# A change to a kernel

A Trainium2 kernel in raw Bass. Each change is traced through the code before it is run; then its result is given, and at the end why.

## The inputs

From the reference program:

~~~python
kernel_name = 'mk_gnn_resnorm_d1_gnn_r64_bde240'
_drawn_inputs = setup_inputs
def setup_inputs(seed: int=0):
    np.random.seed(seed)
    _w = jnp.asarray
    def _rec_inputs():
        import jax
        import jax.numpy as jnp
        _gk = jax.random.key(seed)
        x = -0.0005121 + 1.001 * jax.random.normal(jax.random.fold_in(_gk, 1), (100000, 64), jnp.float32)
        src = jax.random.randint(jax.random.fold_in(_gk, 2), (50000,), 0, 100000, jnp.int32)
        dst = jax.random.randint(jax.random.fold_in(_gk, 3), (50000,), 0, 100000, jnp.int32)
        _o = jnp.argsort(dst, stable=True)
        src = src[_o]
        dst = dst[_o]
        edge_attr_64 = -9.77346e-05 + 0.999888 * jax.random.normal(jax.random.fold_in(_gk, 12), (50000, 64), jnp.float32)
        return (x, src, dst, edge_attr_64)
    x, src, dst, edge_attr_64 = _rec_inputs()
    def _L0_gnn_setup():
        import jax, jax.numpy as jnp
        import numpy as np
        N_NODES = 50000
        N_EDGES = 12500
        D = 64
        H = 128
        key = jax.random.key(seed)
        ks = jax.random.split(key, 8)
        s = 0.05
        return {'nodes': jax.random.normal(ks[0], (N_NODES, D), jnp.float32), 'edges': jax.random.normal(ks[1], (N_EDGES, D), jnp.float32), 'We1': jax.random.normal(ks[2], (3 * D, H), jnp.float32) * s, 'be1': jnp.zeros((H,), jnp.float32), 'We2': jax.random.normal(ks[3], (H, D), jnp.float32) * s, 'be2': jnp.zeros((D,), jnp.float32), 'Wn1': jax.random.normal(ks[4], (2 * D, H), jnp.float32) * s, 'bn1': jnp.zeros((H,), jnp.float32), 'Wn2': jax.random.normal(ks[5], (H, D), jnp.float32) * s, 'bn2': jnp.zeros((D,), jnp.float32), 'senders': jax.random.randint(ks[6], (N_EDGES,), 0, N_NODES, jnp.int32), 'receivers': jax.random.randint(ks[7], (N_EDGES,), 0, N_NODES, jnp.int32)}
    _L0_gnn_all = _L0_gnn_setup()
    _L0_gnn_in = {k: v for k, v in _L0_gnn_all.items() if k in ('We1', 'be1', 'We2', 'be2', 'Wn1', 'bn1', 'Wn2', 'bn2')}
    del _L0_gnn_all
    return {'x': x, 'src': src, 'dst': dst, 'edge_attr_64': edge_attr_64, 'L0_gnn_We1': _L0_gnn_in['We1'], 'L0_gnn_be1': _L0_gnn_in['be1'], 'L0_gnn_We2': _L0_gnn_in['We2'], 'L0_gnn_be2': _L0_gnn_in['be2'], 'L0_gnn_Wn1': _L0_gnn_in['Wn1'], 'L0_gnn_bn1': _L0_gnn_in['bn1'], 'L0_gnn_Wn2': _L0_gnn_in['Wn2'], 'L0_gnn_bn2': _L0_gnn_in['bn2']}
def setup_inputs(seed=0):
    import zlib
    import numpy as np
    out = dict(_drawn_inputs(seed))
    spreads = {'L0_gnn_be1': (0.0, 0.8),
     'L0_gnn_be2': (0.0, 0.646),
     'L0_gnn_bn1': (0.0, 0.1),
     'L0_gnn_bn2': (0.0, 0.1)}
    factors = {'edge_attr_64': 3.648}
    for name, (base, spread) in spreads.items():
        noise = np.random.default_rng([zlib.crc32(name.encode()), seed]).standard_normal(out[name].shape)
        drawn = base * np.exp(spread * noise) if base else spread * noise
        out[name] = jnp.asarray(drawn.astype(out[name].dtype))
    for name, factor in factors.items():
        out[name] = (out[name] * factor).astype(out[name].dtype)
    return out
~~~

## The kernel

This version passes the check below. Parts that the changes do not touch are left out, as marked.

~~~python
from contextlib import ExitStack
import concourse.bass as bass
from concourse import mybir
P = 128
# ... lines 5 to 10 stand in the diff
ACT = mybir.ActivationFunctionType
U = 4
GROUP = U * P
EPS = 1e-5
def gnn_resnorm(nc, x, src, dst, edges, we1, be1, we2, be2, wn1, bn1, wn2, bn2, out):
    N, D = x.shape
    E = src.shape[0]
    H = we1.shape[1]
    REC = H + 2
    EG = -(-E // GROUP)
    ETAIL = (E - (EG - 1) * GROUP) // U
    NG = -(-N // GROUP)
    NTAIL = (N - (NG - 1) * GROUP) // U
    assert D == 64 and H == P and EG % 2 == 0 and NG % 2 == 0
    assert (EG - 1) * GROUP + ETAIL * U == E and (NG - 1) * GROUP + NTAIL * U == N
    EPAIRS, NPAIRS = EG // 2, NG // 2
    ODD = 64
    IDS = ODD + EPAIRS
    SPAN = 3
    XWIN = SPAN * P
    assert EPAIRS <= ODD and U * IDS <= 512 and N >= XWIN
# ... lines 32 to 34 left out
    HALF = 2 * GROUP
    BLOCKS = HALF // P
# ... lines 37 to 41 left out
    ECOLS = E // EROWS
    ROWB = 12
    HIGHS = (N - 1) // (PLAN * P) + 1
    assert HIGHS <= PLAN and ROWB <= PLAN and EROWS * ECOLS == E and N <= PLAN * PLAN * P and NPAIRS == EG and E + P <= EG * GROUP
# ... lines 46 to 52 stand in the diff
    assert ZCOLS * P * ZPARTS == (N + P) * H
    sums_flat = sums.rearrange("n d -> (n d)").rearrange("(p z c) -> p z c", p=P, z=ZPARTS)
    def rows(t, g, n, width):
        return t[bass.ds(g * GROUP, n * U), :].rearrange("(p u) d -> p (u d)", u=U)
    PADP = (EG * GROUP - E) // U
    with ExitStack() as ctx:
        def sb(name, shape, dt=F32):
            return ctx.enter_context(nc.sbuf_tensor(name, shape, dt))
        def ps(name, shape):
            return ctx.enter_context(nc.psum_tensor(name, shape, F32))
        def sem(name):
            return ctx.enter_context(nc.semaphore(name))
        zeros = sb("zeros", [P, ZCOLS])
        ident = sb("ident", [P, P])
        earlier = sb("earlier", [P, P])
        spare = sb("spare", [P, 1])
        before = sb("before", [PLAN, PLAN])
# ... lines 70 to 108 left out
        wn1_xx = sb("wn1_xx", [P, H])
        wn2_sb = sb("wn2_sb", [P, D])
        be1_c = sb("be1_c", [P, 1])
        bn1_c = sb("bn1_c", [P, 1])
        bn2_c = sb("bn2_c", [P, 1])
        end_ids = sb("end_ids", [P, EG, 2, U], I32)
        id_rows = sb("id_rows", [IDS, 2, GROUP], I32)
# ... lines 116 to 128 stand in the diff
        we1_rr_lo = sb("we1_rr_lo", [P, H], F32R)
        gather_ids = sb("gather_ids", [P, 2, 2, U], I32)
        edge_recv = sb("edge_recv", [P, 2, U, 2 * D])
        sender = sb("sender", [P, 2, U * D])
# ... lines 133 to 137 left out
        same = sb("same", [P, 2, P])
# ... lines 139 to 145 left out
        place = sb("place", [P, P])
        place_i = sb("place_i", [P, P], I32)
        half_base = sb("half_base", [P, BLOCKS])
        half_base_i = sb("half_base_i", [P, BLOCKS], I32)
# ... lines 150 to 156 stand in the diff
        sum_t = sb("sum_t", [P, U * P])
        stats = sb("stats", [P, 2 * U, 6])
        meanvar = sb("meanvar", [P, 2 * U, 2])
        std = sb("std", [P, 2 * U])
        rstd = sb("rstd", [P, 2 * U])
        res = sb("res", [P, 4, U * D])
# ... lines 163 to 165 left out
        ps_msg = ps("ps_msg", [P, 512])
        ps_node = ps("ps_node", [P, U * P])
        ps_nh2 = [ps(f"ps_nh{i}", [P, U * P]) for i in range(2)]
        ps_new = ps("ps_new", [P, 512])
        ps_ids = ps_s[:, 0:P]
        ps_sum = ps_msg[:, 0:H]
        ps_ends = (ps_nh2[1], ps_new)
        ps_under = ps_node[0:HIGHS, 0:PLAN + 1]
        ps_starts = ps_nh2[0][0:PLAN, 0:PLAN]
        ps_we2_t, ps_we2n, ps_be2n = ps_eh[0:D, 0:P], ps_eh[:, P:2 * P], ps_eh[:, 2 * P:3 * P]
        ps_faults = ps_new[0:1, 0:1]
# ... lines 177 to 219 left out
        more_first_in = sem("more_first_in")
        more_ids_in = sem("more_ids_in")
        ids_moved = sem("ids_moved")
        ids_turned = sem("ids_turned")
# ... lines 224 to 229 stand in the diff
        xwin_in = sem("xwin_in")
        rel_in = sem("rel_in")
        xhigh_made = sem("xhigh_made")
# ... lines 233 to 258 left out
        x_in = [sem(f"x_in{i}") for i in range(2)]
# ... lines 260 to 272 left out
        n_centered = sem("n_centered")
        n_normed = sem("n_normed")
        NWEIGHTS = 17
        block = ctx.enter_context(nc.Block())
        def pairs(eng, begin, end, step):
            step(begin)
            with eng.Fori(begin + 1, end - 1) as i:
                step(i)
            step(end - 1)
        def is_first(i):
            return isinstance(i, int) and i == 0
        def eparts(i, s):
            return ETAIL if isinstance(i, int) and 2 * i + s == EG - 1 else P
# ... lines 286 to 289 left out
        def is_tail(i, s):
            return isinstance(i, int) and 2 * i + s == EG - 1
        def cols(t, n):
            return t.rearrange("p (u r) -> p u r", u=U)[:, :, 0:n]
        def choose(eng, fast, general_path):
            eng.wait_ge(plan_ready, 1)
            faulty = eng.value_load(general[0:1, 0:1], min_val=0, max_val=1)
            with eng.If(faulty == 0):
                fast()
            with eng.Else():
                general_path()
        UNROLLED = 3
        LAST = (NPAIRS + 1 + LAG) // 2
        def fast_pairs(eng, step, ahead=0, behind=0):
            for i in range(UNROLLED + behind):
                step(i)
            with eng.Fori(UNROLLED + behind, EPAIRS - 1 - ahead) as i:
                step(i)
            for i in range(EPAIRS - 1 - ahead, LAST + 1):
                step(i)
        def has_edges(i):
            return not isinstance(i, int) or i < EPAIRS
        def has_half(i, s, off=0):
            return not isinstance(i, int) or 0 <= 2 * i + s - LAG + off < NPAIRS
        def half_is(i, s, h):
            return isinstance(i, int) and 2 * i + s - LAG == h
        def is_last(h):
# ... lines 317 to 334 stand in the diff
            first = (EG - 1) * GROUP
            return (t[first:first + TFULL * P, :].rearrange("(u p) d -> p u d", p=P),
                    t[first + TFULL * P:E, :])
        def store_rec(eng, i, s):
            g = 2 * i + s
            n = eparts(i, s)
            eng.wait_ge(dst_noted, g + 1)
            eng.wait_ge(rec_made, g + 1)
            if is_tail(i, s):
                full, rest = last_tile_rows(messages)
                eng.dma_start(full, rec[:, s, 0:TFULL, :]).then_inc(rec_out[s], 16)
                eng.dma_start(rest, rec[0:TREST, s, TFULL, :]).then_inc(rec_out[s], 16)
                return
            if by_tile(i, s):
                eng.dma_start(tile_rows(messages, g), rec[:, s, :, :]).then_inc(rec_out[s], 16)
                return
            eng.dma_start(rows(messages, g, n, REC), rec[0:n, s, :, :].rearrange("p u d -> p (u d)"))\
               .then_inc(rec_out[s], 16)
        @block.sync
        def _(sp):
# ... lines 355 to 359 left out
            for w, a in ((we1_er[:, :], we1[0:2 * D, :]), (we1_es[0:D, :], we1[0:D, :]),
# ... lines 361 to 363 left out
                         (wn1_xx[0:D, :], wn1[D:2 * D, :]), (wn1_xx[D:2 * D, :], wn1[D:2 * D, :]),
                         (wn2_sb[:, :], wn2), (be1_c[:, :], be1.rearrange("(h o) -> h o", o=1)),
# ... lines 366 to 369 left out
                sp.dma_start(w, a).then_inc(s_weights, 16)
            sp.wait_ge(pad_made, 2)
            sp.dma_start(messages[E:EG * GROUP, :].rearrange("(p u) d -> p u d", u=U), no_message[:, :, :])\
# ... lines 373 to 379 stand in the diff
                    min_val=0, max_val=N - XWIN, skip_runtime_bounds_check_because="they are kept under it")
                if not is_first(i):
                    sp.wait_ge(xhigh_made, i)
                    sp.wait_ge(xlow_made, i)
                    sp.sem_inc(sp_passed, 1)
                for u in range(U):
                    sp.dma_start(xwin[:, u, :, :].rearrange("p k d -> p (k d)"),
                                 x[bass.ds(base[u], XWIN), :].rearrange("(p k) d -> p (k d)", k=SPAN))\
                      .then_inc(xwin_in, 16)
            def load_places(i):
                if not is_first(i):
                    sp.wait_ge(pick_made, i)
                sp.dma_start(rel_b[:, :], rels[bass.ds(i, 1), :].to_broadcast([P, GROUP])).then_inc(rel_in, 16)
            sp.wait_ge(rels_out, 32)
# ... lines 394 to 405 left out
            def fast():
                def first_edges(h):
                    _, first = nc.values_load_multi_w_load_instructions(
                        starts_row[0:1, bass.ds(h * BLOCKS, BLOCKS)], engines=[mybir.EngineType.SP],
                        min_val=0, max_val=E, skip_runtime_bounds_check_because="they are counts of some of E edges")
                    return first
                def load_windows(h, first, slot, reused):
                    for w in range(2):
# ... lines 414 to 416 left out
                        for k in range(w * U, (w + 1) * U):
                            sp.dma_start(windows[:, slot, k, :], messages[bass.ds(first[k], BLOCK_EDGES), :])\
                              .then_inc(windows_in[slot], 16)
                def load_x(h, slot, reused):
                    if reused:
                        sp.wait_ge(n_turned, h - 1)
                    load_x_of_half(sp, h, slot)
                def step(i):
                    for s in range(2):
                        h = 2 * i + s - LAG
                        load_next = has_half(i, s, 1)
# ... lines 428 to 431 left out
                        if s == 0 and not (isinstance(i, int) and not 1 < i <= EPAIRS + 1):
                            sp.wait_ge(rec_out[1], 16 * (i - 1) + 16 * (isinstance(i, int) and i == EPAIRS + 1))
                            sp.sem_inc(sp_passed, 1)
                        elif s == 1 and not (isinstance(i, int) and not 0 < i <= EPAIRS):
# ... lines 436 to 445 left out
            def general_path():
# ... lines 447 to 452 left out
                pairs(sp, 0, EPAIRS, store_recs)
                for s in range(2):
                    sp.wait_ge(rec_out[s], 16 * EPAIRS + 16 * s)
                def load_rec(i):
                    for s in range(2):
# ... lines 458 to 462 left out
                        sp.dma_start(recin[0:n, s, :, :].rearrange("p u d -> p (u d)"), rows(messages, g, n, REC))\
                          .then_inc(rec_in[s], 16)
                pairs(sp, 0, EPAIRS, load_rec)
                sp.wait_ge(scattered, 16 * U * EG)
                def load_nodes(i, s):
                    h = 2 * i + s
                    if not is_first(i):
                        sp.wait_ge(n_hidden, 2 * h - 2)
# ... lines 471 to 477 stand in the diff
                    for s in range(2):
                        load_nodes(i + 1, s)
                for s in range(2):
                    load_nodes(NPAIRS // 2 - 1, s)
            choose(sp, fast, general_path)
        @block.gpsimd
        def _(pool):
            pool.memset(ident[:, :], 0.0).then_inc(s_const, 1)
# ... lines 486 to 488 left out
            pool.iota(limit[:, :], pattern=[[GROUP, PLAN // BLOCKS], [0, BLOCKS]],
                      base=KNOWN_GROUPS * GROUP - BLOCK_EDGES, channel_multiplier=PLAN // BLOCKS * GROUP)\
# ... lines 491 to 496 left out
            pool.affine_select(out=ident[:, :], in_=ident[:, :], compare_op=ALU.not_equal, fill=1.0,
# ... lines 498 to 503 left out
            def gather_group(i, s, receivers):
# ... lines 505 to 509 left out
                for u in range(U):
                    if receivers:
                        pool.indirect_dma_start(
                            out=edge_recv[:, s, u, D:2 * D], out_offset=None, in_=x,
                            in_offset=bass.IndirectOffsetOnAxis(ap=gather_ids[:, s, 1, u:u + 1], axis=0))\
                            .then_inc(gathered[s], 16)
                        pool.indirect_dma_start(
                            out=sender[:, s, u * D:(u + 1) * D], out_offset=None, in_=x,
                            in_offset=bass.IndirectOffsetOnAxis(ap=gather_ids[:, s, 0, u:u + 1], axis=0))\
                            .then_inc(gathered[s], 16)
                    else:
                        pool.indirect_dma_start(
                            out=edge_recv[:, s, u, D:2 * D], out_offset=None, in_=x,
                            in_offset=bass.IndirectOffsetOnAxis(ap=gather_ids[:, s, 0, u:u + 1], axis=0))\
# ... lines 524 to 527 left out
            def fast():
# ... lines 529 to 532 left out
                with pool.Fori(2, EPAIRS) as i:
                    gather(i)
            def general_path():
# ... lines 536 to 541 left out
                with pool.Fori(2, EPAIRS) as i:
                    gather(i)
                pool.wait_ge(s_zeroed, 16 * ZPARTS)
                def scatter(i):
                    for s in range(2):
                        n = eparts(i, s)
                        for u in range(U):
# ... lines 549 to 554 left out
                            pool.indirect_dma_start(
                                out=sums,
                                out_offset=bass.IndirectOffsetOnAxis(ap=row_id[0:n, u % 2:u % 2 + 1], axis=0),
                                in_=summed[0:n, u % 2, :], in_offset=None, compute_op=ALU.add)\
                                .then_inc(scattered, 16)
                pairs(pool, 0, EPAIRS, scatter)
            choose(pool, fast, general_path)
        @block.tensor
        def _(pe):
            def plan_count():
                pe.wait_ge(plan_onehots, 3)
                for k in range(ROWB):
                    mm = pe.matmul(ps_under, is_hi[:, k, :], under_lo[:, k, :], start=(k == 0), stop=(k == ROWB - 1))
                mm.then_inc(plan_counted, 1)
            def plan_sum():
                pe.wait_ge(plan_under, 1)
                pe.matmul(ps_starts, ident[0:PLAN, 0:PLAN], under[:, 0:PLAN], start=True, stop=False)
                pe.matmul(ps_starts, before[:, :], under[:, PLAN:PLAN + 1].to_broadcast([PLAN, PLAN]),
                          start=False, stop=True).then_inc(plan_summed, 1)
            def faults_sum():
                pe.wait_ge(faults_made, 3)
                for c in range(3):
                    mm = pe.matmul(ps_faults, faults[:, c:c + 1], ones[:, :], start=(c == 0), stop=(c == 2))
                mm.then_inc(faults_summed, 1)
            def stay_warm(bank, n):
                for k in range(n):
                    pe.matmul(bank[:, (k % U) * P:(k % U + 1) * P], ident[:, :], ident[:, :], start=True, stop=True)
# ... lines 582 to 585 left out
            for e in range(2):
                for u in range(U):
                    t = pe.transpose(ps_ends[e][:, u * IDS:(u + 1) * IDS],
                                     id_rows_f[:, e, :].rearrange("g (p u) -> g u p", u=U)[:, u, :],
                                     ident[0:IDS, 0:IDS])
            t.then_inc(ids_turned, 1)
            pe.wait_ge(s_weights, 16 * NWEIGHTS)
            pe.transpose(ps_we2_t, we2_sb[:, :], ident[:, :]).then_inc(we2_turned, 1)
            pe.wait_ge(we2_copied, 1)
            pe.matmul(ps_we2n, we2_t[:, :], wn1_a[:, :], start=True, stop=True)
            pe.matmul(ps_be2n, be2_c[:, :].to_broadcast([D, P]), wn1_a[:, :], start=True, stop=True).then_inc(we2_joined, 1)
            pe.wait_ge(we2_ready, 1)
            def turn_edges(i, s):
# ... lines 599 to 605 left out
                for u in range(U):
                    pe.transpose(ps_er[:, u * P:u * P + n], edge_recv[0:n, s, u, :], ident[0:n, 0:n])
                for v in range(2):
                    t = pe.transpose(ps_s[:, v * P:v * P + n], sender[0:n, s, v * P:(v + 1) * P], ident[0:n, 0:n])
# ... lines 610 to 620 left out
            def turn_senders(i):
# ... lines 622 to 625 left out
                for u in range(U):
                    t = pe.transpose(ps_er[:, u * P:(u + 1) * P], edge_recv[:, 1, u, :], ident[:, :])
# ... lines 628 to 637 left out
            def hide_edges(i, s):
# ... lines 639 to 649 left out
                for v in range(2):
                    for h in range(2):
                        mm = pe.matmul(eh_half(h)[:, v * P:(v + 1) * P], we1_ss[h * D:(h + 1) * D, :],
                                       sender_t[h * D:(h + 1) * D, s, v * P:(v + 1) * P],
                                       start=False, stop=(v == 1))
                mm.then_inc(e_hidden, 1)
            def message_edges(i, s):
# ... lines 657 to 661 left out
                for u in range(U):
                    mm = pe.matmul(ps_msg[0:n, u * H:(u + 1) * H], ehid[:, s, u * P:u * P + n], we2n[:, :],
                                   start=True, stop=True)
                mm.then_inc(e_msg, 1)
# ... lines 666 to 688 stand in the diff
                pe.wait_ge(n_summed, h + 1)
                if not first:
                    pe.wait_ge(n_centered, h)
                for u in range(U):
                    t = pe.transpose(ps_new[:, u * P:(u + 1) * P], sum_t[:, u * P:(u + 1) * P], ident[:, :])
# ... lines 694 to 703 left out
            def fast():
                def add_messages(h, slot, w):
                    for b in range(U):
                        mm = pe.matmul(ps_nh2[w][:, :].rearrange("p (u b r) -> p b u r", u=U, b=U)[:, b, :, :],
                                       windows[:, slot, U * w + b, 0:H],
                                       onehot[:, slot, U * w + b, :].rearrange("p (u r) -> p u r", u=U),
                                       start=False, stop=(b == U - 1))
                    mm.then_inc(n_hidden, 1)
                def turned_ahead(i, s):
                    return isinstance(i, int) and 1 < 2 * i + s <= LAG
# ... lines 714 to 721 left out
                def step(i):
                    for s in range(2):
                        h = 2 * i + s - LAG
                        first = half_is(i, s, 0)
                        edges_too, nodes_too = has_edges(i), has_half(i, s)
                        if is_first(i) and s == 0:
                            continue
# ... lines 729 to 735 stand in the diff
                        if edges_too and s == 0:
                            hide_edges(i, s)
                        elif edges_too:
                            hide_picked(i)
                        if nodes_too:
                            hide_x(h, 1 - s, first)
                        if has_half(i, s, -1):
# ... lines 743 to 748 left out
                        if turned_ahead(i + s, 1 - s):
                            if 2 * i + s == 3:
                                stay_warm(ps_new, 20)
                            turn_group(i + s, 1 - s)
                        if edges_too:
                            if has_half(i, s, -1):
                                pe.wait_ge(n_summed, h)
                            message_edges(i, s)
                        if has_half(i, s, -1):
                            turn_back(h - 1, half_is(i, s, 1))
                fast_pairs(pe, step, behind=1)
            def general_path():
# ... lines 761 to 764 left out
                pairs(pe, 0, EPAIRS, edge_groups)
                def sum_group(i):
                    for s in range(2):
                        n = eparts(i, s)
                        pe.wait_ge(rec_in[s], 16 * i + 16)
                        for u in range(U):
# ... lines 771 to 774 left out
                            pe.matmul(ps_ids[:, 0:n], recin[0:n, s, u, H:H + 1].to_broadcast([n, P]),
                                      ident[0:n, 0:n], start=True, stop=True).then_inc(ids_spread, 1)
# ... lines 777 to 780 left out
                                      start=True, stop=True).then_inc(sum_made, 1)
                pairs(pe, 0, EPAIRS, sum_group)
                pe.wait_ge(sum_copied, U * EG)
# ... lines 784 to 790 stand in the diff
                            for u in range(U):
                                mm = pe.matmul(ps_nh2[w][:, u * P:(u + 1) * P], aggt[:, 2 * s + w, u * H:(u + 1) * H],
                                               ident[:, :], start=False, stop=(u == U - 1))
                            mm.then_inc(n_hidden, 1)
# ... lines 795 to 798 left out
                pairs(pe, 0, NPAIRS // 2, node_halves)
            choose(pe, fast, general_path)
        @block.scalar
        def _(act):
            def stage_ids(g, s, use, before=None):
                if not is_first(use):
                    act.wait_ge(gathered[s], 2 * U * 16 * use + U * 16 * s if before is None else before)
                act.activation(gather_ids[:, s, :, :],
                               end_ids[:, bass.ds(g, 1), :, :].rearrange("p g e u -> p (g e) u"), ACT.Copy)\
                   .then_inc(ids_staged, 1)
            def load_rows(i, s):
# ... lines 810 to 821 left out
                act.dma_start(edge_recv[0:n, s, :, 0:D],
                             edges[bass.ds(g * GROUP, n * U), :].rearrange("(p u) d -> p u d", u=U))\
# ... lines 824 to 849 left out
            def stage_ahead(i, s):
                if not isinstance(i, int) or 2 * i + s + 3 < EG:
                    stage_ids(2 * i + s + 3, 1 - s, i + 1 + s)
            def stage_ahead_fast(i, s):
                if not isinstance(i, int) or 2 * i + s + 3 < EG:
# ... lines 855 to 864 left out
            def copy_nodes(h, slot, first):
# ... lines 866 to 869 left out
                act.activation(node_t[:, slot, :], ps_node[:, :], ACT.Copy).then_inc(node_copied, 1)
            def relu_nodes(h, w, first):
# ... lines 872 to 874 left out
                act.activation(nhid[:, w, :], ps_nh2[w][:, :], ACT.Relu, bias=bn1_c[:, 0:1]).then_inc(n_relu, 1)
            def store_half(h, slot):
                if is_last(h):
                    for w, n in ((0, P), (1, NTAIL)):
                        act.wait_ge(n_normed, h + w + 1)
                        act.dma_start(rows(out, 2 * h + w, n, D), res[0:n, 2 * slot + w, :]).then_inc(res_out[slot], 16)
                else:
                    act.wait_ge(n_normed, h + 1)
                    act.dma_start(rows_of_half(out, h), res[:, 2 * slot:2 * slot + 2, :]).then_inc(res_out[slot], 16)
            def root_nodes(h, first):
# ... lines 885 to 887 left out
                act.activation(std[:, :], meanvar[:, :, 1], ACT.Sqrt, bias=eps[:, 0:1]).then_inc(n_std, 1)
            for e, t in enumerate((src, dst)):
                act.dma_start(end_ids[:, 0, e, :], t[0:GROUP].rearrange("(p u) -> p u", u=U)).then_inc(first_ids_in, 16)
            with nc.allow_non_contiguous_dma(reason="ids of one group by tile"):
                for e, t in enumerate((src, dst)):
                    act.dma_start(end_ids[:, 1, e, :], t[GROUP:2 * GROUP].rearrange("(u p) -> p u", u=U))\
# ... lines 894 to 899 left out
            for e, t in enumerate((dst, src)):
# ... lines 901 to 908 left out
                act.dma_start(id_rows[IDS - 1:IDS, e, 0:ETAIL * U],
                              t[(EG - 1) * GROUP:E].rearrange("(g r) -> g r", g=1)).then_inc(more_ids_in, 16)
# ... lines 911 to 932 left out
            def fast():
# ... lines 934 to 967 left out
                for h in range(2 * LAST - LAG, NPAIRS):
                    store_half(h, h % 2)
            def general_path():
                edge_groups(0)
                with act.Fori(1, EPAIRS - 2) as i:
                    edge_groups(i)
                for i in range(EPAIRS - 2, EPAIRS):
# ... lines 975 to 984 left out
                pairs(act, 0, EPAIRS, sum_group)
# ... lines 986 to 994 left out
                pairs(act, 0, NPAIRS // 2, node_halves)
            choose(act, fast, general_path)
            act.wait_ge(res_out[0], 16 * (NPAIRS // 2))
            act.wait_ge(res_out[1], 16 * (NPAIRS // 2) + 16)
        @block.vector
        def _(dve):
# ... lines 1001 to 1018 left out
            dve.tensor_scalar(blk16[:, :], blk[:, :], row_first[:, 0:1], None, ALU.subtract).then_inc(blk16_made, 1)
# ... lines 1020 to 1022 left out
            for k in range(1, ROWB + 1):
                if k > 2:
                    dve.wait_ge(rows_below, k - 2)
                dve.tensor_scalar(is_below[:, k % 2, :], blk16[:, :], float(k), None, ALU.is_lt, ALU.add,
# ... lines 1027 to 1032 left out
            dve.tensor_tensor(row_count[:, :], row_below[:, 1:ROWB + 1], row_below[:, 0:ROWB], ALU.subtract)\
# ... lines 1034 to 1036 left out
            dve.tensor_tensor(is_hi[:, :, :], row_hi[:, :].unsqueeze(2).to_broadcast([EROWS, ROWB, HIGHS]),
                              count_to[:, 0:HIGHS].unsqueeze(1).to_broadcast([EROWS, ROWB, HIGHS]), ALU.is_equal)\
               .then_inc(plan_onehots, 1)
            dve.tensor_tensor(under_lo[:, :, :], row_lo[:, :].unsqueeze(2).to_broadcast([EROWS, ROWB, PLAN + 1]),
                              count_to[:, :].unsqueeze(1).to_broadcast([EROWS, ROWB, PLAN + 1]), ALU.is_lt)\
# ... lines 1042 to 1044 left out
            dve.tensor_tensor(under_lo[:, :, :], under_lo[:, :, :],
                              row_count[:, :].unsqueeze(2).to_broadcast([EROWS, ROWB, PLAN + 1]), ALU.mult)\
               .then_inc(plan_onehots, 1)
            def note_receivers(i, s):
                if not is_first(i):
                    dve.wait_ge(rec_out[s], 16 * i)
                dve.tensor_copy(rec[:, s, :, H:REC],
                                end_ids[:, bass.ds(2 * i + s, 1), 1, :].rearrange("p g u -> p (g u)")
                                .unsqueeze(2).to_broadcast([P, U, 2])).then_inc(dst_noted, 1)
            def make_rec(i, s):
                dve.wait_ge(e_msg, 2 * i + s + 1)
                dve.tensor_tensor(rec[:, s, :, 0:H], ps_msg[:, :].rearrange("p (u d) -> p u d", u=U),
                                  be2n_b[:, :].unsqueeze(1).to_broadcast([P, U, H]), ALU.add)\
# ... lines 1058 to 1062 left out
            dve.wait_ge(more_ids_in, 128)
            natural = id_rows[ODD:IDS, 1, :].rearrange("q (u p) -> q u p", u=U)
            dve.tensor_scalar(tile_base[ODD:IDS, :], natural[:, :, 0], N - XWIN, None, ALU.min).then_inc(rels_made, 1)
            dve.wait_ge(rels_made, 1)
# ... lines 1067 to 1072 stand in the diff
                                id_rows[ODD:IDS, e, :].rearrange("q (u p) -> q u p", u=U)).then_inc(ids_moved, 1)
            dve.wait_ge(plan_counted, 1)
            dve.tensor_copy(under[0:HIGHS, :], ps_under).then_inc(plan_under, 1)
            dve.wait_ge(ids_turned, 1)
            for e in range(2):
                for s in range(2):
                    q = (FIRST_GROUPS + 1 - s) // 2
                    dve.tensor_copy(end_ids[:, :, e, :].rearrange("p (q s) u -> p s q u", s=2)[:, s, q:EPAIRS, :],
                                    ps_ends[e][:, 0:U * IDS].rearrange("p (u c) -> p c u", u=U)
                                    [:, ODD * s + q:ODD * s + EPAIRS, :]).then_inc(ids_laid, 1)
# ... lines 1083 to 1086 left out
            dve.wait_ge(rels_made, 2)
            dve.tensor_reduce(rel_worst[ODD:IDS, :], rel[ODD:IDS, :, :].rearrange("q u p -> q (u p)"), AX_X, ALU.max)\
               .then_inc(rels_made, 1)
            dve.tensor_tensor(in_order[:, :], dstp[:, 0:ECOLS], dstp[:, 1:ECOLS + 1], ALU.is_gt).then_inc(order_seen, 1)
            dve.tensor_scalar(row_over[:, :], row_below[:, ROWB:ROWB + 1], float(ECOLS), None, ALU.is_lt)\
               .then_inc(order_seen, 1)
            dve.wait_ge(rels_made, 3)
            dve.tensor_scalar(faults[ODD:IDS, 2:3], rel_worst[ODD:IDS, :], float(XWIN - 1), None, ALU.is_gt)\
# ... lines 1095 to 1098 left out
            dve.tensor_tensor(over[:, 0, :], under[:, 1:PLAN + 1], under[:, 0:PLAN], ALU.subtract).then_inc(over_made, 1)
# ... lines 1100 to 1103 left out
            dve.tensor_tensor(over[:, 1, :], ps_starts, limit[:, :], ALU.subtract).then_inc(over_made, 1)
# ... lines 1105 to 1107 left out
            dve.tensor_scalar(worst_over[:, 0:1], worst[:, 0:1], float(BLOCK_EDGES), None, ALU.is_gt)\
# ... lines 1109 to 1113 left out
            def make_picks(i):
# ... lines 1115 to 1117 left out
                for k in range(SPAN):
                    pk = dve.tensor_scalar(pick[:, k, :], rel_b[:, :], spot[:, k:k + 1], None, ALU.is_equal)
                pk.then_inc(pick_made, 1)
            def make_receivers_low(i):
                dve.wait_ge(xhigh_made, i + 1)
                dve.tensor_tensor(xparts[:, :, :, D:2 * D], xwin[:, :, :, :], xparts[:, :, :, 0:D], ALU.subtract)\
# ... lines 1124 to 1132 left out
            dve.tensor_tensor(we1_rr_lo[:, :], we1_rr[:, :], we1_rr_hi[:, :], ALU.subtract).then_inc(rr_low, 1)
# ... lines 1134 to 1136 left out
            def sum_nodes(h, slot, first):
# ... lines 1138 to 1141 left out
                dve.scalar_tensor_tensor(out=sum_t[:, :], in0=ps_msg[:, :], scalar=bn2_c[:, 0:1], in1=node_t[:, slot, :],
                                         op0=ALU.add, op1=ALU.add).then_inc(n_summed, 1)
            def node_stats(h, first):
                dve.wait_ge(n_back, h + 1)
                for u in range(2 * U):
                    st = dve.bn_stats(stats[:, u, :], ps_new[:, u * D:(u + 1) * D])
                st.then_inc(n_stats, 1)
                dve.wait_ge(n_stats, h + 1)
                if not first:
                    dve.wait_ge(n_std, h)
                dve.sem_inc(dve_passed, 1)
                for u in range(2 * U):
# ... lines 1154 to 1175 stand in the diff
                    dve.wait_ge(base_moved, h + 1)
                    if not is_first(use):
                        dve.wait_ge(n_hidden, 2 * h - 2)
                    dve.tensor_tensor(in_block[:, slot, :], windows[:, slot, :, H], half_base[:, :], ALU.subtract)\
                       .then_inc(placed, 1)
                    dve.wait_ge(placed, h + 3)
                    dve.tensor_scalar(half_base[:, :], half_base[:, :], float(HALF), None, ALU.add)\
                       .then_inc(base_moved, 1)
                    dve.tensor_tensor(onehot[:, slot, :, :], place[:, :].unsqueeze(1).to_broadcast([P, BLOCKS, P]),
                                      in_block[:, slot, :].unsqueeze(2).to_broadcast([P, BLOCKS, P]), ALU.is_equal)\
                       .then_inc(onehot_made, 1)
                def step(i):
                    for s in range(2):
                        h = 2 * i + s - LAG
                        if has_edges(i):
                            note_receivers(i, s)
                        if has_half(i, s, -2):
                            node_stats(h - 2, half_is(i, s, 2))
# ... lines 1194 to 1207 stand in the diff
                pairs(dve, 0, EPAIRS, edge_groups)
                def sum_group(i):
                    for s in range(2):
                        n = eparts(i, s)
                        for u in range(U):
# ... lines 1213 to 1227 left out
                            dve.tensor_tensor_reduce(same_earlier[0:n, 0:n], same[0:n, b, 0:n], earlier[0:n, 0:n],
                                                     1.0, 0.0, ALU.mult, ALU.add, n_earlier[0:n, b:b + 1])\
# ... lines 1230 to 1235 left out
                            dve.tensor_tensor(to_spare[0:n, b:b + 1], spare[0:n, :], receiver, ALU.subtract)\
# ... lines 1237 to 1241 left out
                            dve.scalar_tensor_tensor(out=row_id[0:n, b:b + 1], in0=to_spare[0:n, b:b + 1],
                                                     scalar=is_later[0:n, b:b + 1], in1=receiver,
                                                     op0=ALU.mult, op1=ALU.add).then_inc(row_made, 1)
                dve.wait_ge(placed, 2)
                pairs(dve, 0, EPAIRS, sum_group)
# ... lines 1247 to 1251 left out
                pairs(dve, 0, NPAIRS // 2, node_halves)
# ... lines 1253 to 1255 left out
def kernel(**inputs):
# ... lines 1257 to 1262 left out
    for name in _INS:
        a = _np.ascontiguousarray(inputs[name])
        arrays[f"in_{name}"] = a
        args.append(nc.dram_tensor(f"in_{name}", a.shape, _mybir.dt.from_np(a.dtype), kind="ExternalInput").ap())
    out = nc.dram_tensor("out_0", inputs['x'].shape, F32, kind="ExternalOutput").ap()
# ... lines 1268 to 1270 left out
~~~

## The check

Each version is built for the chip and then run in the instruction-level simulator with its race detector on. The run must end, and the outputs must be finite and agree with the reference within bounds. A version can fail by a data race, a semaphore race, a deadlock, NaN or inf, wrong values, a read of memory that it has not written, or a refusal by the build. The simulator fills memory that was never written with NaN and refuses most reads of bytes that still belong to an earlier tile.

## Change 1, to the kernel above

~~~diff
--- before.py
+++ after.py
@@ -5,6 +5,7 @@
 F32 = mybir.dt.float32
 F32R = mybir.dt.float32r
 BF16 = mybir.dt.bfloat16
+F16 = mybir.dt.float16
 AX_X = mybir.AxisListType.X
 I32 = mybir.dt.int32
 ALU = mybir.AluOpType
@@ -46,7 +47,7 @@
     starts = nc.dram_tensor("starts", [PLAN, PLAN], I32, kind="Internal").ap()
     messages = nc.dram_tensor("messages", [EG * GROUP, REC], F32, kind="Internal").ap()
     bases = nc.dram_tensor("bases", [EPAIRS, U], I32, kind="Internal").ap()
-    rels = nc.dram_tensor("rels", [EPAIRS, GROUP], F32, kind="Internal").ap()
+    rels = nc.dram_tensor("rels", [EPAIRS, GROUP], F16, kind="Internal").ap()
     sums = nc.dram_tensor("sums", [N + P, H], F32, kind="Internal").ap()
     ZPARTS = 24
     ZCOLS = (N + P) * H // P // ZPARTS
@@ -116,13 +117,14 @@
         id_rows_f = sb("id_rows_f", [IDS, 2, GROUP])
         tile_base = sb("tile_base", [IDS, U], I32)
         rel = sb("rel", [IDS, U, P])
+        rel16 = sb("rel16", [IDS, U, P], F16)
         rel_worst = sb("rel_worst", [IDS, 1])
         bases_row = sb("bases_row", [1, EPAIRS * U], I32)
         spot_i = sb("spot_i", [P, SPAN], I32)
         spot = sb("spot", [P, SPAN])
         xwin = sb("xwin", [P, U, SPAN, D])
         xparts = sb("xparts", [P, U, SPAN, 2 * D], F32R)
-        rel_b = sb("rel_b", [P, GROUP])
+        rel_b = sb("rel_b", [P, GROUP], F16)
         pick = sb("pick", [P, SPAN, GROUP], F32R)
         recv_t = sb("recv_t", [P, U * P], F32R)
         we1_rr_hi = sb("we1_rr_hi", [P, H], F32R)
@@ -150,7 +152,7 @@
         in_block = sb("in_block", [P, 2, BLOCKS])
         onehot = sb("onehot", [P, 2, BLOCKS, P])
         no_message = sb("no_message", [PADP, U, REC])
-        xt = sb("xt", [P, 2, U, 2, D])
+        xt = sb("xt", [P, 2, 2, U, D])
         aggt = sb("aggt", [P, 4, U * H])
         node_t = sb("node_t", [P, 2, U * P])
         nhid = sb("nhid", [P, 2, U * P])
@@ -224,6 +226,7 @@
         ids_laid = sem("ids_laid")
         edges_in = [sem(f"edges_in{i}") for i in range(2)]
         rels_made = sem("rels_made")
+        rels_cut = sem("rels_cut")
         rels_out = sem("rels_out")
         bases_in = sem("bases_in")
         spotted = sem("spotted")
@@ -317,18 +320,14 @@
             return isinstance(h, int) and h == NPAIRS - 1
         def rows_of_half(t, h):
             return t[bass.ds(h * HALF, HALF), :].rearrange("(w p u) d -> p w (u d)", w=2, u=U)
-        def load_x_of_half(eng, h, slot):
-            for w in range(2):
-                n = NTAIL if w == 1 and is_last(h) else P
-                eng.dma_start(xt[0:n, slot, :, w, :],
-                              x[bass.ds(h * HALF + w * GROUP, n * U), :].rearrange("(p u) d -> p u d", u=U))\
-                   .then_inc(x_in[slot], 16)
-        def load_rows_of_half(eng, t, h, tile, slot, s_done):
+        def load_rows_of_half(eng, t, h, tile, s_done):
             if is_last(h):
                 for w, n in ((0, P), (1, NTAIL)):
-                    eng.dma_start(tile[0:n, 2 * slot + w, :], rows(t, 2 * h + w, n, D)).then_inc(s_done, 16)
+                    eng.dma_start(tile[0:n, w, :], rows(t, 2 * h + w, n, D)).then_inc(s_done, 16)
             else:
-                eng.dma_start(tile[:, 2 * slot:2 * slot + 2, :], rows_of_half(t, h)).then_inc(s_done, 16)
+                eng.dma_start(tile, rows_of_half(t, h)).then_inc(s_done, 16)
+        def load_x_of_half(eng, h, slot):
+            load_rows_of_half(eng, x, h, xt[:, slot, :, :, :].rearrange("p w u d -> p w (u d)"), x_in[slot])
         def tile_rows(t, g):
             return t[bass.ds(g * GROUP, GROUP), :].rearrange("(u p) d -> p u d", u=U)
         def last_tile_rows(t):
@@ -373,7 +372,8 @@
               .then_inc(pad_out, 16)
             sp.wait_ge(rels_made, 2)
             sp.dma_start(bases, tile_base[ODD:IDS, :]).then_inc(rels_out, 16)
-            sp.dma_start(rels, rel[ODD:IDS, :, :].rearrange("q u p -> q (u p)")).then_inc(rels_out, 16)
+            sp.wait_ge(rels_cut, 1)
+            sp.dma_start(rels, rel16[ODD:IDS, :, :].rearrange("q u p -> q (u p)")).then_inc(rels_out, 16)
             def load_receivers(i):
                 _, base = nc.values_load_multi_w_load_instructions(
                     bases_row[0:1, bass.ds(i * U, U)], engines=[mybir.EngineType.SP],
@@ -471,7 +471,7 @@
                         sp.sem_inc(sp_passed, 1)
                         sp.wait_ge(n_turned, h - 1)
                     load_x_of_half(sp, h, s)
-                    load_rows_of_half(sp, sums, h, aggt, s, x_in[s])
+                    load_rows_of_half(sp, sums, h, aggt[:, 2 * s:2 * s + 2, :], x_in[s])
                 for s in range(2):
                     load_nodes(0, s)
                 with sp.Fori(0, NPAIRS // 2 - 2) as i:
@@ -666,23 +666,25 @@
             def turn_x(h, slot, first):
                 if not first:
                     pe.wait_ge(node_copied, h)
-                for u in range(U):
-                    t = pe.transpose(ps_node[:, u * P:(u + 1) * P],
-                                     xt[:, slot, u, :, :].rearrange("p w d -> p (w d)"), ident[:, :])
+                for k in range(U):
+                    w, u = k // 2, k % 2 * 2
+                    t = pe.transpose(ps_node[:, k * P:(k + 1) * P],
+                                     xt[:, slot, w, u:u + 2, :].rearrange("p u d -> p (u d)"), ident[:, :])
                 t.then_inc(n_turned, 1)
             def hide_x(h, slot, first):
                 pe.wait_ge(node_copied, h + 1)
                 if not first:
                     pe.wait_ge(n_relu, 2 * h)
-                for u in range(U):
-                    for w in range(2):
-                        pe.matmul(ps_nh2[w][:, u * P:(u + 1) * P], wn1_xx[w * D:(w + 1) * D, :],
-                                  node_t[w * D:(w + 1) * D, slot, u * P:(u + 1) * P], start=(u == 0), stop=False)
+                for k, w, u in ((0, 0, 0), (2, 1, 1), (1, 0, 2), (3, 1, 3), (2, 1, 0), (0, 0, 1), (3, 1, 2), (1, 0, 3)):
+                    r = u % 2
+                    pe.matmul(ps_nh2[w][:, u * P:(u + 1) * P], wn1_xx[r * D:(r + 1) * D, :],
+                              node_t[r * D:(r + 1) * D, slot, k * P:(k + 1) * P], start=(k % 2 == 0 and u == w), stop=False)
             def new_nodes(h):
                 pe.wait_ge(n_relu, 2 * h + 2)
-                for u in range(U):
-                    for w in range(2):
-                        mm = pe.matmul(ps_msg[w * D:(w + 1) * D, u * P:(u + 1) * P], wn2_sb[:, :],
+                for k in range(U):
+                    for r in range(2):
+                        w, u = k // 2, k % 2 * 2 + r
+                        mm = pe.matmul(ps_msg[r * D:(r + 1) * D, k * P:(k + 1) * P], wn2_sb[:, :],
                                        nhid[:, w, u * P:(u + 1) * P], start=True, stop=True)
                 mm.then_inc(n_new, 1)
             def turn_back(h, first):
@@ -729,7 +731,7 @@
                         if edges_too and not turned_ahead(i, s):
                             turn_group(i, s)
                         if nodes_too:
-                            pe.wait_ge(x_in[1 - s], 32 * (i - 2 + s))
+                            pe.wait_ge(x_in[1 - s], 16 * (i - 2 + s) + 16 * is_last(h))
                             turn_x(h, 1 - s, first)
                         if has_half(i, s, -1):
                             add_messages(h - 1, s, 1)
@@ -784,7 +786,7 @@
                 def node_halves(i):
                     for s in range(2):
                         h = 2 * i + s
-                        pe.wait_ge(x_in[s], 48 * i + (64 if isinstance(i, int) and h == NPAIRS - 1 else 48))
+                        pe.wait_ge(x_in[s], 32 * i + (64 if is_last(h) else 32))
                         turn_x(h, s, is_first(i) and s == 0)
                         hide_x(h, s, is_first(i) and s == 0)
                         for w in range(2):
@@ -1067,6 +1069,8 @@
             dve.tensor_tensor(rel[ODD:IDS, :, :], natural,
                               tile_base[ODD:IDS, :].unsqueeze(2).to_broadcast([EPAIRS, U, P]), ALU.subtract)\
                .then_inc(rels_made, 1)
+            dve.wait_ge(rels_made, 2)
+            dve.tensor_scalar(rel16[ODD:IDS, :, :], rel[ODD:IDS, :, :], -1.0, float(XWIN), ALU.max, ALU.min).then_inc(rels_cut, 1)
             dve.tensor_copy(id_rows_f[0:ODD, :, :], id_rows[0:ODD, :, :]).then_inc(ids_moved, 1)
             for e in range(2):
                 dve.tensor_copy(id_rows_f[ODD:IDS, e, :].rearrange("q (p u) -> q u p", u=U),
@@ -1154,22 +1158,23 @@
                     ag = dve.bn_aggr(meanvar[:, u, :], stats[:, u, :])
                 ag.then_inc(n_aggr, 1)
             def norm_nodes(h, slot, use):
-                result = res[:, 2 * slot:2 * slot + 2, :].rearrange("p w (u d) -> p u w d", u=U)
+                result = res[:, 2 * slot:2 * slot + 2, :].rearrange("p w (u d) -> p (w u) d", u=U)
                 if not is_first(use):
                     dve.wait_ge(res_out[slot], 16 * use)
                 dve.wait_ge(n_aggr, h + 1)
-                dve.tensor_tensor(result, ps_new[:, :].rearrange("p (u w d) -> p u w d", u=U, w=2),
-                                  meanvar[:, :, 0].rearrange("p (u w) -> p u w", u=U).unsqueeze(3)
-                                  .to_broadcast([P, U, 2, D]), ALU.subtract).then_inc(n_centered, 1)
+                dve.tensor_tensor(result, ps_new[:, :].rearrange("p (u d) -> p u d", d=D),
+                                  meanvar[:, :, 0:1].to_broadcast([P, 2 * U, D]), ALU.subtract).then_inc(n_centered, 1)
                 dve.wait_ge(n_std, h + 1)
                 dve.reciprocal(rstd[:, :], std[:, :]).then_inc(n_rstd, 1)
                 dve.wait_ge(n_centered, h + 1)
                 dve.wait_ge(n_rstd, h + 1)
-                halves = ((0, 1), (1, 2)) if is_last(h) else ((0, 2),)
-                for w, v in halves:
-                    part = result[:, :, w:v, :]
-                    dve.tensor_tensor(part, part, rstd[:, :].rearrange("p (u w) -> p u w", u=U)[:, :, w:v].unsqueeze(3)
-                                      .to_broadcast([P, U, v - w, D]), ALU.mult).then_inc(n_normed, 1)
+                parts = 2 if is_last(h) else 1
+                n = 2 * U // parts
+                for k in range(parts):
+                    r = slice(k * n, (k + 1) * n)
+                    dve.tensor_tensor(result[:, r, :], result[:, r, :],
+                                      rstd[:, r].unsqueeze(2).to_broadcast([P, n, D]), ALU.mult)\
+                       .then_inc(n_normed, 1)
             def fast():
                 def make_onehots(h, slot, use):
                     dve.wait_ge(windows_in[slot], 16 * BLOCKS * (use + 1))
@@ -1194,14 +1199,14 @@
                             norm_nodes(h - 2, 1 - s, i - 4 + s)
                         if has_half(i, s, -1):
                             sum_nodes(h - 1, s, half_is(i, s, 1))
+                        if has_half(i, s):
+                            make_onehots(h, 1 - s, i - 3 + s)
                         if s == 0 and has_edges(i) and not is_first(i):
                             make_receivers_low(i)
                         if s == 1 and has_edges(i + 1):
                             make_picks(i + 1)
                         if has_edges(i):
                             make_rec(i, s)
-                        if has_half(i, s, 1):
-                            make_onehots(h + 1, s, i - 2)
                 fast_pairs(dve, step, behind=2)
             def general_path():
                 dve.memset(zeros[:, :], 0.0).then_inc(zeros_made, 1)
~~~

### Trace

1. The diff, hunk by hunk.
 - `F16` alias.
 - DRAM `rels` becomes F16.
 - New `rel16` [IDS,U,P] F16; `rel_b` becomes F16.
 - `xt` goes from [P,2,U,2,D] to [P,2,2,U,D].
 - New semaphore `rels_cut`.
 - `load_rows_of_half` takes a sliced tile; `load_x_of_half` calls it, so `x_in` gets fewer increments.
 - SP waits `rels_cut` and stores `rel16`.
 - `load_nodes` passes an `aggt` slice.
 - `turn_x`, `hide_x`, `new_nodes` get a new block order in `ps_node`, `node_t`, `ps_msg`.
 - Two `x_in` waits on PE change.
 - DVE clamps `rel` into `rel16`.
 - `norm_nodes` is reindexed over `res`, `ps_new`, `meanvar`, `rstd`.
 - `make_onehots` moves from the end of one half-step into the next.

2. Constants. E=50000 gives EG=98, EPAIRS=49, ETAIL=84. N=100000 gives NG=196, NPAIRS=98, NTAIL=40. LAG is in a left-out line. The old wait `32 * (i - 2 + s)` on `x_in[1 - s]` must be 32·(h//2+1) with h=2i+s-LAG, which fits LAG=5: (i,s)=(2,1) is h=0, wait 32; (3,0) is h=1, wait 32. LAST=(98+1+5)//2=52.

3. Is fp16 wide enough for `rel`? `rel` is F32. The new `tensor_scalar(... -1.0, float(XWIN), ALU.max, ALU.min)` limits it to [-1,384] before the write. Integers that small are exact in fp16. Values in 0..383 stay as they were; -1 and 384 equal no `spot` of a 384-row window. `rel_worst` still reads the F32 `rel`, so the fault test is not blinded. Closed by the clamp line.

4. Order around `rel16`. `rels_made` is 1 after `tile_base` and 2 after `rel`; DVE waits 2 before reading `rel`, which covers the same-engine read-after-write that the Trainium skill's Vector page says DRAIN does not cover. SP waits `rels_cut` 1 before the DMA, and the DMA reads partitions 64..112, exactly those written. Source and destination are both F16, so there is no cast on the SP queue; the reload into `rel_b` is F16 to F16 too. `make_picks` compares F16 input with an F32 `spot` into F32R; the Vector page converts each operand on load. `rel16` adds 1024 bytes and `rel_b` drops 1024.

5. Loads of `xt`. The source `"(w p u) d -> p w (u d)"` is [128,2,256]; the destination `xt[:, slot]` rearranged `p w (u d)` is [128,2,256], dim 0 the partitions. The last half uses `tile[0:n, w, :]` with n=128, then 40. Rows 40..127 of w=1 keep h=95's finite data and are not stored, since `store_half` writes 0:n. For `aggt`, the slice is [128,2,512] against `sums` rows of U·H=512: matches.

6. `x_in` counts. Fast: h=0 at (2,1): 16·1 for one DMA. Middle, i=20,s=0: h=35, 18th load on slot 1, 16·18=288. Last: h=97 at (51,0): 16·49+16=800; slot 1 gets 48 single loads and one double, 768+32=800. Inside `Fori` the `h` is symbolic, so `is_last(h)` is False and adds 0. Can a later DMA fill an earlier count? `load_x` waits `n_turned` ≥ h-1, meaning half h-2 was turned and hence its full count consumed. General: 32 per half, wait 32i+32; the last is 32·48+64=1600, equal to 48·32+64. Both close.

7. `turn_x`: k gives w=k//2 and u=0 or 2; two adjacent u rows make 128 columns. `node_t` block k therefore holds, in partitions 64r..64r+63, node (w, 2(k%2)+r). The `hide_x` tuples need k=2w+u//2: (0,0,0), (2,1,1), (1,0,2), (3,1,3), (2,1,0), (0,0,1), (3,1,2), (1,0,3) all satisfy it and cover all eight (w,u). `r=u%2` picks the partition half, and `wn1_xx` holds the same rows in both halves. The output column u·P+p in bank w is the same as before, which is what `add_messages` and the `aggt` products expect.

8. Start flags. `k % 2 == 0 and u == w` is true for (0,0,0) and (2,1,1) only. Those are the first matmul issued into `ps_nh2[0]` and `ps_nh2[1]`. Does starting bank 1 at columns 128..255 leave columns 0..127 stale? The PSUM page of the Trainium skill says the first flag clears the whole bank's bits over the written quadrants, so (2,1,0) overwrites. No second start clears a partial sum.

9. Row tiles. K=64 at partitions 0 or 64 makes two row tiles. Order as (row,bank): (0,0),(1,1),(0,0),(1,1),(0,1),(1,0),(0,1),(1,0). The old code tied row w to bank w. Now the fourth and fifth are different row tiles on bank 1, adjacent. The PSUM page warns that such writes can collide if simultaneous. They write disjoint columns, and all are on PE in queue order, so no value is misordered. Whether the check models overlap inside one engine's queue is not shown. This stays a real hardware doubt, not a certain failure.

10. `new_nodes`: block k, partitions 64r.. receive `nhid[:, w, u]` with u=2(k%2)+r, the same placement as `node_t`; `sum_nodes` adds them elementwise. Column tiles 0 and 64 have disjoint partitions. `turn_back` yields `ps_new` column k·128+r·64+d = (4w+u)·64+d.

11. `norm_nodes`: stats index 4w+u; `result` as `p (w u) d` has strides 256 and 64, uniform, index 4w+u; `meanvar[:, :, 0:1]` is [P,8,1], broadcast to [P,8,64]. Last half: parts=2, n=4, slices 0:4 (w=0) and 4:8 (w=1), two `n_normed` increments, matching ACT's `h + w + 1`. Otherwise one increment. The multiply still waits `n_centered` and `n_rstd`. Closed.

12. `make_onehots` indices: h=2i+s-5 has parity 1-s, and h//2=i-3+s. (2,1): h=0, slot 0, use 0. (3,0): h=1, slot 1, use 0. i=20,s=1: h=36, slot 0, use 18. (51,0): h=97, slot 1, use 48. Each half is made once, in order, so `placed` ≥ h+3 and `base_moved` ≥ h+1 keep their sequence. The Fori starts at i=5, after all first uses.

13. Does moving it later create a cycle? DVE at half h now does `node_stats(h-2)`, `norm_nodes(h-2)` and `sum_nodes(h-1)` first. `sum_nodes(h-1)` needs PE `new_nodes(h-1)`, which needs both `n_relu` of h-1, hence `add_messages(h-1, s, 1)`, which uses the onehot of the preceding DVE half-step. Those PE calls precede any need for half h's onehot if block w=0 of h is added after `new_nodes(h-1)`. That place is in left-out lines opening under `if has_half(i, s, -1)`; the printed frame is consistent with `new_nodes(h-1)` first. `make_onehots(h)` waits `n_hidden` ≥ 2h-2, complete once h-2's w=1 block was added in the previous PE half-step. `windows_in` for h comes from loads that had to be possible half a step earlier before, so it is a weaker demand. It precedes `make_rec(i, s)`, whose `e_msg` comes from `message_edges` after `n_summed` ≥ h: already met.

14. Did anything lean on the old position? The `ps_msg` rewrite by `new_nodes(h-1)` after `make_rec` of the previous half-step was not ordered by onehot(h-1), which was made before that record in the old order as well. `in_block[slot]` and `onehot[slot]` reuse is still held by `n_hidden`.

15. Weighing. Layout, counts and dtypes all close. The riskiest new access is `hide_x`'s write into `ps_nh2[1]` starting at u=1, closed by `start=(k % 2 == 0 and u == w)` being true once per bank on its first matmul. Remaining doubts are the adjacent row tiles on one bank and the unseen PE lines around w=0 messages. The forecast is a pass.

Verdict before the run: it passes the check (chance of passing: 83 in 100).

### Result

The version failed with a data race.

~~~text
PsumBankConflict: PSUM bank conflict (core 0): PE WRITE(ps_nh1) and the earlier PE WRITE(ps_nh1) both use PSUM bank 6, partitions 0-31, and nothing orders them: the earlier instruction is PE instruction #205 and engine PE is only synchronized with PE instructions through #198. PSUM collision: two Tensor Engine matmuls from different row tiles (stationary operands at SBUF partitions 64 and 0, tiling mode 64x128) write the same PSUM bank quadrant (partitions 0-127 and 0-127) without ordering. The PE array runs different row tiles of one tiling mode concurrently; on trn2 this is NRT error 1004 (PSUM_COLLISION) at 4 or more fp32 columns per matmul and silently wrong sums at 1-2 columns.
Prior Instruction I-2122 :  PE Matmult out=[dt.float32@ps_nh1_set+384:[[512, 128], [1, 128]]] in=[dt.float32@node_t_set+65920:[[1024, 64], [1, 128]], dt.float32@wn1_xx_set+8192:[[128, 64], [1, 128]]] start_tensor_calc=False stop_tensor_calc=False tile_size=(64, 128) tile_position=(64, 0) 
Current Instruction I-2123 :  PE Matmult out=[dt.float32@ps_nh1_set:[[512, 128], [1, 128]]] in=[dt.float32@node_t_set+256:[[1024, 64], [1, 128]], dt.float32@wn1_xx_set:[[128, 64], [1, 128]]] start_tensor_calc=False stop_tensor_calc=False tile_size=(64, 128) tile_position=(0, 0) 
~~~

## Trying a fix

Step 9 found it: I-2122 is its fourth tuple, `(3, 1, 3)`, at `tile_position=(64, 0)`, and I-2123 its fifth, `(2, 1, 0)`, at row 0. In `ps_nh1` queue order is insufficient; a completion wait is needed where the rows swap banks, which also separates the `ps_nh2[0]` writes.

~~~diff
--- before.py
+++ after.py
@@ -276,4 +276,5 @@
         n_centered = sem("n_centered")
         n_normed = sem("n_normed")
+        x_half_hid = sem("x_half_hid")
         NWEIGHTS = 17
         block = ctx.enter_context(nc.Block())
@@ -676,8 +677,14 @@
                 if not first:
                     pe.wait_ge(n_relu, 2 * h)
-                for k, w, u in ((0, 0, 0), (2, 1, 1), (1, 0, 2), (3, 1, 3), (2, 1, 0), (0, 0, 1), (3, 1, 2), (1, 0, 3)):
+                for c, (k, w, u) in enumerate(((0, 0, 0), (2, 1, 1), (1, 0, 2), (3, 1, 3),
+                                               (2, 1, 0), (0, 0, 1), (3, 1, 2), (1, 0, 3))):
                     r = u % 2
-                    pe.matmul(ps_nh2[w][:, u * P:(u + 1) * P], wn1_xx[r * D:(r + 1) * D, :],
-                              node_t[r * D:(r + 1) * D, slot, k * P:(k + 1) * P], start=(k % 2 == 0 and u == w), stop=False)
+                    if c == U:
+                        pe.wait_ge(x_half_hid, h + 1)
+                    mm = pe.matmul(ps_nh2[w][:, u * P:(u + 1) * P], wn1_xx[r * D:(r + 1) * D, :],
+                                   node_t[r * D:(r + 1) * D, slot, k * P:(k + 1) * P],
+                                   start=(k % 2 == 0 and u == w), stop=False)
+                    if c == U - 1:
+                        mm.then_inc(x_half_hid, 1)
             def new_nodes(h):
                 pe.wait_ge(n_relu, 2 * h + 2)
~~~

Before the swap each bank sees one row tile, after it the other; the wait on the fourth matmul also covers the third, since matmuls complete in order. Every half calls `hide_x` once, in order, in either path, so `h + 1` is exact; later increments follow the wait. One semaphore more is a small risk. The run stopped early, so the moved `make_onehots` and its left-out PE partners remain the larger doubt. Chance of passing: 86 in 100.

The patched version passed the check.

The pass confirms that the wait on `x_half_hid` supplies the missing order, in the check only, as the patched version was not run on a chip. The patch cures the fault and adds no more order than the two banks need. It keeps the new layout and the issue order of `hide_x`. The result does not show which branch of `choose` ran, so "in either path" rests on the code.

## Why change 1 failed

The deciding rule is in the message and on the PSUM page: different row tiles of one tiling mode can run concurrently and may not write one bank × quadrant without an order between them, even at disjoint columns. Before the change `w` chose both the half of `wn1_xx` and the bank of `ps_nh2`, so within `hide_x` each bank was written by one row tile only. A chip can meet the same fault (not run): 128 fp32 columns exceed the four at which the page reports error 1004.

The trace in hindsight. Step 9 went wrong. It found the exact pair and recalled the collision warning, then set both aside with "They write disjoint columns, and all are on PE in queue order, so no value is misordered".

Neither reason answers the rule. The PSUM page guards by bank × quadrant, not by address, and each output here spans partitions 0-127. Queue order does not separate row tiles: the TensorE page shows matmuls on different row groups starting about 4 ns apart and running concurrently. A wait on the earlier matmul's completion does separate them, and the patched version has one between the fourth and the fifth. Step 9 also named only bank 1: by its own list the third and the sixth matmul write bank 0 from different row tiles, and the same wait orders them.

Step 15 then ranked the start flag as the riskiest access and left the real fault as a remaining doubt. Step 8's account of the start flags holds, and the counts recomputed from step 6 (288, 800, 1600) are right.

To carry over. When a change reorders or remaps row-tiled matmuls, such as the K=64 ones here, write the row tile, the bank and the quadrants of each in issue order. Two different row tiles of one tiling mode on one PSUM bank × quadrant with nothing ordering them can collide, whatever the columns and although both are on the TensorE queue.
